# A change to a kernel

A Trainium2 kernel in raw Bass. Each change is traced through the code before it is run; then its result is given, and at the end why.

## The inputs

From the reference program:

~~~python
kernel_name = 'mk_dlrm_tower_d1_rec_r8_170c80'
~~~

The reference program's inputs, by name, type and shape:

~~~text
r_dense_t: float32 [512, 256]
ids: int32 [512, 26]
tbl_0: float32 [1250, 64]
tbl_1: float32 [12500, 64]
tbl_2: float32 [125000, 64]
tbl_3: float32 [12500, 64]
tbl_4: float32 [1250, 64]
tbl_5: float32 [1000, 64]
tbl_6: float32 [12500, 64]
tbl_7: float32 [1250, 64]
tbl_8: float32 [12500, 64]
tbl_9: float32 [125000, 64]
tbl_10: float32 [1000, 64]
tbl_11: float32 [1000, 64]
tbl_12: float32 [1250, 64]
tbl_13: float32 [12500, 64]
tbl_14: float32 [12500, 64]
tbl_15: float32 [12500, 64]
tbl_16: float32 [12500, 64]
tbl_17: float32 [1000, 64]
tbl_18: float32 [1000, 64]
tbl_19: float32 [1250, 64]
tbl_20: float32 [1000, 64]
tbl_21: float32 [125000, 64]
tbl_22: float32 [1000, 64]
tbl_23: float32 [1250, 64]
tbl_24: float32 [1000, 64]
tbl_25: float32 [1000, 64]
W_top1: float32 [768, 512]
b_top1: float32 [512]
W_top2: float32 [512, 256]
b_top2: float32 [256]
W_top3: float32 [256, 1]
L0_rec_Wd: float32 [128, 256]
L0_rec_gd: float32 [128]
L0_rec_bd: float32 [128]
L0_rec_Ws: float32 [128, 64]
L0_rec_gs: float32 [128]
L0_rec_bs: float32 [128]
L0_rec_Wsi: float32 [32, 26]
L0_rec_gsi: float32 [32]
L0_rec_bsi: float32 [32]
L0_rec_Wl: float32 [512, 528]
L0_rec_gl: float32 [512]
L0_rec_bl: float32 [512]
~~~

## The kernel

This version passes the check below. Parts that the changes do not touch are left out, as marked.

~~~python
from contextlib import ExitStack
import concourse.bass as bass
from concourse import mybir
F32 = mybir.dt.float32
I32 = mybir.dt.int32
ALU = mybir.AluOpType
ACT = mybir.ActivationFunctionType
AX = mybir.AxisListType.X
P = 128
BATCH, NSP, DSP = 512, 26, 64
E, PROJ = 128, 32
FLIN, FOUT = 512, 384
DENSE, H1, H2 = 256, 512, 256
EPS = 1e-5
BLOCKS, BU, HS, US = 4, 4, 64, 16
UNITS = BLOCKS * BU
BS = 2 * HS
SLOTS = HS * NSP // P
ALL_SLOTS = BLOCKS * SLOTS
NEW = ((0, 4), (4, 7), (7, 10), (10, 13))
SPAN = 6
KD, KZ, K1, K2 = DENSE // P, FOUT // P, H1 // P, H2 // P
COLS = PROJ + 1
CW = 5
FIRST = [1, 5, 9, 15, 20, 25, 30]
ROWS = [PROJ + 1 - i for i in FIRST]
BASE = [0] + [PROJ + 2 + sum(ROWS[1:q]) for q in range(1, 7)]
KL = BASE[6] + ROWS[6]
EXTRA = PROJ
LAST = BLOCKS - 1
LINEAR = BU + 2
PS = BS // 2
FIRST_IDS = 2 * NEW[0][1]
NA = PROJ + 2
GQ = 8
HD_STEPS = (4, 5, 9, 13)
GROUPS = ((0, 1), (1, 1), (2, 1), (LAST, 2), (LAST, 2))
NG = len(GROUPS)
WIDTHS = (KD * E, E, P, SLOTS * PROJ, SLOTS * SPAN, 1, PROJ, CW * PROJ, CW, 1, CW, 1, CW, 1, 2 * KZ)
SMALL = [sum(WIDTHS[:n]) for n in range(len(WIDTHS) + 1)]
LATE_WIDTHS = (P, H2, H2, H2 // 2, H2 // 2)
LATE = [sum(LATE_WIDTHS[:n]) for n in range(len(LATE_WIDTHS) + 1)]
SP_RELAYS, POOL_RELAYS = (0, 2, 4), (1, 3, 5, 6)
def first_sample(c):
    return P * c // NSP
def pieces(j):
    out = []
    for c in range(SLOTS):
        lo = max(US * j, first_sample(c))
        hi = min(US * j + US - 1, (P * c + P - 1) // NSP)
        if lo <= hi:
            out.append((c, lo, hi + 1))
    return out
def tower(nc, table, ids, small, rows, bs_rows, dense, wl, w1, w2, late, out):
    with ExitStack() as ctx:
        def sb(name, shape, dt=F32):
            return ctx.enter_context(nc.sbuf_tensor(name, shape, dt))
        def ps(name):
            return ctx.enter_context(nc.psum_tensor(name, [P, 512], F32))
        def sem(name):
            return ctx.enter_context(nc.semaphore(name))
# ... lines 62 to 90 left out
        B = sb("B", [P, 2, US * PROJ])
# ... lines 92 to 118 left out
        U = sb("U", [P, 2, US * PROJ])
# ... lines 120 to 123 left out
        T = sb("T", [P, 2, 2, US, 2 + PROJ])
# ... lines 125 to 178 left out
        def zs_of(k):
            b, g = GROUPS[k]
            n = 7 * CW * (BS // g)
            at = max(0, k - LAST) * n
            return Zs[:, b % 2, at:at + n].rearrange("p (c s) -> p c s", s=BS // g)
        def zt_of(k):
            b, g = GROUPS[k]
            n = CW * (BS // g)
            at = max(0, k - LAST) * n
            return Zt[:, b, at:at + n].rearrange("p (c s) -> p c s", s=BS // g)
        def z_places(u, gq):
            k = u // BU if u < BU * LAST else LAST + u % BU // 2
            lo = 2 * US * (u % (BU // GROUPS[k][1])) + GQ * gq
            bank = psZ if u < UNITS - 1 else psU
            return (zs_of(k)[:, 0:COLS, lo:lo + GQ].rearrange("p c s -> p s c"),
                    bank[gq * PROJ:(gq + 1) * PROJ, 0:GQ * COLS].rearrange("p (s c) -> p s c", s=GQ))
        def relay(queue, k, q, landed):
            queue.dma_start(zt_of(k)[BASE[q]:BASE[q] + ROWS[q], :, :],
                            zs_of(k)[FIRST[q] - 1:PROJ, CW * q:CW * (q + 1), :]).then_inc(landed, 16)
        block = ctx.enter_context(nc.Block())
        @block.sync
        def _(sp):
# ... lines 201 to 223 left out
            for k in range(NG):
                n = P // GROUPS[k][1]
                at = k * BS if k < LAST else LAST * BS + (k - LAST) * PS
                sp.wait_ge(y_ready, k + 1)
                sp.dma_start(out[at:at + n, :], y_all[0:n, k:k + 1]).then_inc(d_out, 16)
# ... lines 229 to 248 left out
        def _(pe):
            def transposes(u):
                b, (lo, hi) = u // BU, NEW[u % BU]
                pe.wait_ge(sT_ready, u) if u else pe.wait_ge(wsT_ready, 1)
                for n, c in enumerate(range(lo, hi)):
                    pe.wait_ge(gathered[SLOTS * b + c], 32)
                    mm = pe.transpose(psT[:, n * P:(n + 1) * P], g_sb[:, SLOTS * b + c, :], eye_sb)
                mm.then_inc(tr_done, 1)
            def norms(u):
                lo, hi = NEW[u % BU]
                pe.wait_ge(sT_ready, u + 1)
                if u == 0:
                    pe.wait_ge(gram_ready, 2)
                else:
                    pe.wait_ge(A_mul, u)
                for n in range(hi - lo):
                    mm = pe.matmul(psG[:, n * P:(n + 1) * P], sT[:, u % 2, n * P:(n + 1) * P], gram[:, :],
                                   start=True, stop=True)
                mm.then_inc(G_done, 1)
            def mix(u):
                b, j = u // BU, u % BU
                pe.wait_ge(s_scaled, u + 1)
                if u == 0:
                    pe.wait_ge(wsi_ready, 1)
                    pe.wait_ge(bias_kept, 1)
                else:
                    pe.wait_ge(U_ready, u)
                ps_ = pieces(j)
# ... lines 277 to 282 left out
            def project(u):
                last = u == UNITS - 1
                if last:
                    pe.wait_ge(B_added, 2 * u - 1)
                    pe.matmul(psB[0][:, :].rearrange("p (s j) -> p s j", j=PROJ), bs_sb[0:1, 0:E],
                              wsum[:, :].rearrange("p (o j) -> p o j", o=1).broadcast_to([1, US, PROJ]),
                              start=True, stop=False)
                pe.wait_ge(U_ready, u + 1)
                if u == 0:
                    pe.wait_ge(w_prep, 5)
                else:
                    pe.wait_ge(B_added, 2 * u)
                for h in range(2):
                    pe.matmul(psB[h][:, :], ws_g[h * DSP:(h + 1) * DSP, :], U[h * DSP:(h + 1) * DSP, u % 2, :],
                              start=not (last and h == 0), stop=True).then_inc(B_done, 1)
            def inner(u):
                pe.wait_ge(x_in, u + 1)
                if u == 0:
                    pe.wait_ge(xT_ready, 1)
                elif u == UNITS - 1:
                    pe.wait_ge(U_ready, UNITS)
                else:
                    pe.wait_ge(Z_kept, 4 * u)
                bank = psZ if u < UNITS - 1 else psU
                for quarters in ((0, 1, 2, 3),) if u < UNITS - 1 else ((0, 1), (2, 3)):
                    pe.wait_ge(T_ready, 2 * u + 1 + quarters[-1] // 2)
                    for n in range(GQ):
                        for gq in quarters:
                            h, s = gq // 2, (gq % 2) * GQ + n
                            mm = pe.matmul(bank[gq * PROJ:(gq + 1) * PROJ, n * COLS:(n + 1) * COLS],
                                           T[:, u % 2, h, s, 2:2 + PROJ], T[:, u % 2, h, s, 0:COLS],
                                           start=True, stop=True)
                            if n == GQ - 1:
                                mm.then_inc(Z_done, 1)
            def linear(k, lo=0, hi=CW):
                b, g = GROUPS[k]
                s, w = P // g, FLIN // g
                if lo == 0:
                    if k < LAST:
                        pe.wait_ge(d_zt[k], 7 * 16)
                        if k:
                            pe.wait_ge(h2_added, k)
                        else:
                            pe.wait_ge(x1_ready, 1)
                            pe.wait_ge(m_kept, 1)
                    else:
                        pe.wait_ge(d_zt[k], len(SP_RELAYS) * 16)
                        pe.wait_ge(d_zt_pool[k - LAST], len(POOL_RELAYS) * 16)
                        if k == LAST:
                            pe.wait_ge(sT_ready, UNITS)
                        else:
                            pe.wait_ge(T_ready, 2 * UNITS)
                for jj in range(lo, hi):
                    for n in range(g):
                        mm = pe.matmul(psL[k][n * s:(n + 1) * s, 0:w], zt_of(k)[0:KL, jj, :], wl_g[0:KL, jj, n * w:(n + 1) * w],
                                       start=(jj == 0), stop=(jj == CW - 1))
                if hi == CW:
                    mm.then_inc(W_done, 1)
            def turn_z(k):
                g = GROUPS[k][1]
                pe.wait_ge(zc_ready, k + 1)
                if k < LAST:
                    pe.wait_ge(hd_ready, (2, 3, 4)[k])
                elif k == LAST:
                    pe.wait_ge(A_mul, UNITS)
                for c in range(KZ if g == 1 else 2):
                    mm = pe.transpose(psQ[k][:, c * P:(c + 1) * P], zc[:, c * P:(c + 1) * P], eye_sb)
                mm.then_inc(ztr_done, 1)
            def place(c, g):
                n, tiles = divmod(c, K1 // g)
                return slice(tiles * P + n * (P // g), tiles * P + (n + 1) * (P // g))
            def top1(k, lo=0, hi=KZ):
                g = GROUPS[k][1]
                s, w = P // g, H1 // g
                if lo == 0:
                    pe.wait_ge(zT_ready, k + 1)
                    pe.wait_ge(z_squared, min(k, LAST) + 1)
                    if k == 0:
                        pe.wait_ge(w1_ready, KZ)
                    if k == NG - 1:
                        pe.wait_ge(h2_added, LAST)
                for c in range(lo, hi):
                    for n in range(g):
                        mm = pe.matmul(psF[k][n * s:(n + 1) * s, 0:w], zT[:, place(c, g)],
                                       w1_g[:, c, n * w:(n + 1) * w], start=(c == 0), stop=(c == KZ - 1))
                if hi == KZ:
                    mm.then_inc(h1_done, 1)
            def turn_h(k):
                g = GROUPS[k][1]
                pe.wait_ge(h1_ready, k + 1)
                for c in range(K1 // g):
                    mm = pe.transpose(psR[k][:, c * P:(c + 1) * P], h1[:, c * P:(c + 1) * P], eye_sb)
                mm.then_inc(htr_done, 1)
            def layer2(k):
                g = GROUPS[k][1]
                s, w = P // g, H2 // g
                pe.wait_ge(h1T_ready, k + 1)
                if k == 0:
                    pe.wait_ge(d_w2, 16)
                if k == NG - 1:
                    pe.wait_ge(z_squared, NG)
                for c in range(K1):
                    for n in range(g):
                        mm = pe.matmul(psO[k][n * s:(n + 1) * s, 0:w], h1T[:, place(c, g)],
                                       w2_sb[:, c, n * w:(n + 1) * w], start=(c == 0), stop=(c == K1 - 1))
                mm.then_inc(h2_done, 1)
            def fold(k):
                pe.wait_ge(z_squared, k + 1)
                pe.wait_ge(Z_kept, 4 * UNITS)
                pe.wait_ge(d_late, 16)
                pe.matmul(psS[k][:, 0:1], same_sb, ssq[:, k:k + 1], start=True, stop=True).then_inc(folded, 1)
            def fold_y(k):
                pe.wait_ge(y_summed, k + 1)
                pe.wait_ge(sd_ready, k + 1)
                pe.matmul(psS[k][0:PS, 0:1], same_sb[:, 0:PS], y_part[:, k:k + 1], start=True,
                          stop=True).then_inc(y_folded, 1)
            def dense_part(b):
                if b == 0:
                    pe.wait_ge(d_w1d, 16)
                    pe.wait_ge(bz_ready, 1)
                else:
                    pe.wait_ge(hd_ready, b)
                if b >= 2:
                    pe.wait_ge(h1T_ready, b - 1)
                for k, g, at in ((b, 1, 0),) if b < LAST else ((LAST, 2, 0), (LAST + 1, 2, H1 // 2)):
                    s, w = P // g, H1 // g
                    first = b * P + (k - b) * s
                    for c in range(KD + 1):
                        for n in range(g):
                            mm = pe.matmul(psH[n * s:(n + 1) * s, at:at + w],
                                           dense_sb[:, c, first:first + s] if c < KD else one_r[0:1, 0:s],
                                           w1_sb[:, KZ + c, n * w:(n + 1) * w] if c < KD else bz[0:1, n * w:(n + 1) * w],
                                           start=(c == 0), stop=(c == KD))
                mm.then_inc(hd_done, 1)
            def bias_part():
                pe.wait_ge(d_w1, 16)
                pe.wait_ge(x1_ready, 1)
                for k in range(KZ):
                    pe.matmul(psH[0:1, :], bl_c[:, k:k + 1], w1_sb[:, k, :], start=(k == 0), stop=False)
                pe.matmul(psH[0:1, :], one_r[0:1, 0:1], bs_sb[0:1, E:], start=False, stop=True).then_inc(bz_done, 1)
            def shift_part(lo, hi):
                if lo == 0:
                    pe.wait_ge(am_ready, 1)
                    pe.wait_ge(d_wl, 16)
                for jj in range(lo, hi):
                    mm = pe.matmul(psW[0:NA, :], am[0:KL, jj, :], wl_sb[0:KL, jj, :], start=(jj == 0),
                                   stop=(jj == CW - 1))
                if hi == CW:
                    mm.then_inc(m_done, 1)
            def x_part():
                pe.wait_ge(x_col, 1)
                for s in range(4):
                    mm = pe.transpose(psZ[:, s * P:(s + 1) * P], xn[:, s, :], eye_sb)
                mm.then_inc(x_tr, 1)
            def x_sum():
                pe.matmul(psH[EXTRA:EXTRA + 2, :], ones2[:, :], xT[:, :], start=True, stop=True).then_inc(x1_done, 1)
            pe.wait_ge(d_small, 16)
            pe.wait_ge(w_prep, 2)
            pe.transpose(psT[:, 0:P], ws_c[:, :], eye_sb).then_inc(wsT_done, 1)
            pe.wait_ge(wsT_ready, 1)
            pe.matmul(psG[:, 0:P], wsT[:, :], wsT[:, :], start=True, stop=True).then_inc(gram_done, 1)
            pe.wait_ge(w_prep, 4)
            pe.matmul(psU[0:1, 0:PROJ], sel_sb, wsi_c[:, 0, :], start=True, stop=True).then_inc(wsum_done, 1)
            pe.wait_ge(d_dense, 16)
            for s in range(4):
                for k in range(KD):
                    mm = pe.matmul(psH[:, s * E:(s + 1) * E], dense_sb[:, k, s * P:(s + 1) * P],
                                   wd_sb[:, k, :], start=(k == 0), stop=(k == KD - 1))
            mm.then_inc(x_mul, 1)
            pe.wait_ge(d_bs, 16)
            pe.wait_ge(wsum_ready, 1)
            pe.matmul(psU[:, 0:PROJ], bs_sb[:, 0:E], wsum[:, :], start=True, stop=True).then_inc(bias_done, 1)
            transposes(0)
            norms(0)
            def step(t):
                b, j = (t - LINEAR) // BU, (t - LINEAR) % BU
                late_step = 0 <= b < LAST
                mix(t)
                if t == UNITS - 2:
                    linear(b, 0, 2)
                if t + 1 < UNITS:
                    transposes(t + 1)
                if late_step and j == 1 and t < UNITS - 1:
                    turn_z(b)
                if late_step and j == 2:
                    turn_h(b)
                project(t)
                if t + 1 < UNITS:
                    norms(t + 1)
                else:
                    turn_z(b)
                if t:
                    inner(t - 1)
                if t == 0:
                    x_part()
                if t == 1:
                    shift_part(0, 3)
                if t == 2:
                    shift_part(3, CW)
                    x_sum()
                if t == 3:
                    bias_part()
                if t in HD_STEPS:
                    dense_part(HD_STEPS.index(t))
                if late_step and j == 0:
                    linear(b, 2 if t == UNITS - 2 else 0, CW)
                if late_step and j == 1 and t < UNITS - 1:
                    top1(b)
                if late_step and j == 2:
                    layer2(b)
            for t in range(UNITS):
                step(t)
            top1(LAST - 1, 0, 2)
            inner(UNITS - 1)
            top1(LAST - 1, 2, KZ)
            linear(LAST)
            turn_h(LAST - 1)
            turn_z(LAST)
            layer2(LAST - 1)
            fold(LAST)
            top1(LAST)
            linear(LAST + 1)
            turn_h(LAST)
            turn_z(LAST + 1)
            layer2(LAST)
            top1(LAST + 1)
            fold(LAST + 1)
            fold_y(LAST)
            turn_h(LAST + 1)
            layer2(LAST + 1)
            fold_y(LAST + 1)
        @block.scalar
        def _(act):
            def rows_out(u):
                lo, hi = NEW[u % BU]
                act.wait_ge(tr_done, u + 1)
                if u >= 2:
                    act.wait_ge(G_done, u - 1)
                act.activation(sT[:, u % 2, 0:(hi - lo) * P], psT[:, 0:(hi - lo) * P], ACT.Copy).then_inc(sT_ready, 1)
            def deviation_a(u):
                n = 2 * (NEW[u % BU][1] - NEW[u % BU][0])
                act.wait_ge(A_q, u + 1)
                if u:
                    act.wait_ge(A_r, u)
                act.activation(sdA[:, 0:n], qA[:, 0:n], ACT.Sqrt, bias=eps_c[:, :], scale=1.0 / E).then_inc(A_sd, 1)
            def keep_u(u):
                act.wait_ge(U_done, u + 1)
                if u >= 2:
                    act.wait_ge(B_done, 2 * (u - 1))
                act.activation(U[:, u % 2, :], psU[:, :], ACT.Copy).then_inc(U_ready, 1)
            def squares_b(u, h):
                if u == UNITS - 1 and h == 0:
                    act.wait_ge(B_done, 2 * u + 1)
                    at = psB[0][:, :]
                else:
                    act.wait_ge(B_added, min(2 * u + h + 1, 2 * UNITS - 1))
                    at = B[:, h, :]
                if u:
                    act.wait_ge(B_summed, 2 * (u - 1) + h + 1)
                act.activation(sqB[:, h, :], at, ACT.Square).then_inc(B_squared, 1)
            def deviation_b(u, h):
                act.wait_ge(B_summed, 2 * u + h + 1)
                if u:
                    act.wait_ge(B_recip, 2 * (u - 1) + h + 1)
                act.activation(sdB[:, h, :], ssB[:, h, :], ACT.Sqrt, bias=eps_c[:, :],
                               scale=1.0 / PROJ).then_inc(B_sd, 1)
            def enter_x(u):
                if u == 0:
                    act.wait_ge(xT_ready, 1)
                    act.wait_ge(fills, 2)
                if u >= 2:
                    act.wait_ge(Z_done, 4 * (u - 1))
                act.activation(T[:, u % 2, :, :, 1:2],
                               xT[:, 2 * US * u:2 * US * (u + 1)].rearrange("p (h s o) -> p h s o", h=2, o=1),
                               ACT.Copy).then_inc(x_in, 1)
            def keep_z(u, gq):
                b, j = u // BU, u % BU
                act.wait_ge(Z_done, 4 * u + gq + 1)
                if j == 0 and gq == 0:
                    if b == 0:
                        act.wait_ge(fills, 5)
                    if b >= 2:
                        act.wait_ge(d_zt[b - 2], 7 * 16)
                to, product = z_places(u, gq)
                act.activation(to, product, ACT.Copy).then_inc(Z_kept, 1)
            def keep_zc(k):
                n = FOUT if k < LAST else 2 * P
                act.wait_ge(W_done, k + 1)
                if k:
                    act.wait_ge(ztr_done, k)
                act.activation(zc[:, 0:n], psL[k][:, 0:n], ACT.Copy).then_inc(zc_ready, 1)
            def square_z(k):
                n = FLIN // GROUPS[k][1]
                if k:
                    act.wait_ge(z_squared, k)
                act.activation(z_sq[:, 0:n], psL[k][:, 0:n], ACT.Square,
                               accum_out=ssq[:, k:k + 1]).then_inc(z_squared, 1)
            def keep_zT(k):
                n = FOUT if k < LAST else 2 * P
                act.wait_ge(ztr_done, k + 1)
                if k:
                    act.wait_ge(h1_done, k)
                act.activation(zT[:, 0:n], psQ[k][:, 0:n], ACT.Copy).then_inc(zT_ready, 1)
            def deviation_z(k):
                if k < LAST:
                    act.wait_ge(z_squared, k + 1)
                    at = ssq[:, k:k + 1]
                else:
                    act.wait_ge(folded, k - LAST + 1)
                    at = psS[k][:, 0:1]
                act.activation(sd[:, k:k + 1], at, ACT.Sqrt, bias=eps_c[:, :], scale=1.0 / FLIN).then_inc(sd_ready, 1)
            def relu_h(k):
                n = H1 // GROUPS[k][1]
                act.wait_ge(htr_done, k + 1)
                if k:
                    act.wait_ge(h2_done, k)
                act.activation(h1T[:, 0:n], psR[k][:, 0:n], ACT.Relu).then_inc(h1T_ready, 1)
            def keep_hd(b):
                act.wait_ge(hd_done, b + 1)
                act.activation(hd[:, b, :], psH[:, :], ACT.Copy).then_inc(hd_ready, 1)
            def sum_wl(lo, hi):
                if lo == 0:
                    act.wait_ge(d_wl, 16)
                for jj in range(lo, hi):
                    act.activation(wl_g[:, jj, :], wl_sb[:, jj, :], ACT.Identity,
                                   accum_out=wl_sum[:, jj:jj + 1]).then_inc(wl_summed, 1)
            def scale_wl(lo, hi):
                if lo == 0:
                    act.wait_ge(wl_mean, 1)
                    act.wait_ge(wl_summed, CW)
                for jj in range(lo, hi):
                    act.activation(wl_g[:, jj, :], wl_sb[:, jj, :], ACT.Identity, bias=wl_off[:, jj:jj + 1],
                                   scale=gg[:, jj:jj + 1]).then_inc(wl_scaled, 1)
            act.wait_ge(d_ids, 16)
            act.dma_start(dense_sb[:, :, :], dense).then_inc(d_dense, 16)
            act.dma_start(rows_sb[:, :], rows.broadcast_to([P, rows.shape[1]])).then_inc(d_rows, 16)
            act.dma_start(bs_sb[:, :], bs_rows).then_inc(d_bs, 16)
            act.wait_ge(eps_ready, 1)
            act.activation(first_root[:, :], eps_c[:, :], ACT.Sqrt)
            act.wait_ge(wsT_done, 1)
            act.activation(wsT[:, :], psT[:, 0:P], ACT.Copy).then_inc(wsT_ready, 1)
            act.wait_ge(wsum_done, 1)
            act.activation(wsum[:, :], psU[0:1, 0:PROJ], ACT.Copy).then_inc(wsum_ready, 1)
            act.wait_ge(x_stat, 2)
            act.activation(xsd[:, :], xmv[:, :, 1], ACT.Sqrt, bias=eps_c[:, :]).then_inc(x_sd, 1)
            rows_out(0)
            sum_wl(0, 2)
            deviation_a(0)
            sum_wl(2, CW)
            def step(t):
                b, j = (t - LINEAR) // BU, (t - LINEAR) % BU
                late_step = 0 <= b < LAST
                if late_step and j == 1:
                    keep_zc(b)
                    square_z(b)
                keep_u(t)
                if t + 1 < UNITS:
                    rows_out(t + 1)
                if late_step and j == 1 and t < UNITS - 1:
                    keep_zT(b)
                if late_step and j == 2:
                    relu_h(b)
                if t - 1 in HD_STEPS:
                    keep_hd(HD_STEPS.index(t - 1))
                if t == 4:
                    act.wait_ge(bz_done, 1)
                    act.activation(bz[:, :], psH[0:1, :], ACT.Copy).then_inc(bz_ready, 1)
                squares_b(t, 0)
                squares_b(t, 1)
                if t == 0:
                    act.wait_ge(x_tr, 1)
                    act.activation(xT[:, :], psZ[:, :], ACT.Copy).then_inc(xT_ready, 1)
                enter_x(t)
                if t + 1 < UNITS:
                    deviation_a(t + 1)
                if 0 < t < UNITS - 1:
                    keep_z(t - 1, 0)
                deviation_b(t, 0)
                if t == UNITS - 1:
                    keep_zT(b)
                    deviation_b(t, 1)
                    for gq in range(3):
                        keep_z(t - 1, gq)
                elif t:
                    keep_z(t - 1, 1)
                    keep_z(t - 1, 2)
                    deviation_b(t, 1)
                    keep_z(t - 1, 3)
                else:
                    deviation_b(t, 1)
                if late_step and j == 1 and t < UNITS - 1:
                    deviation_z(b)
                if t == 1:
                    scale_wl(0, 2)
                if t == 2:
                    scale_wl(2, 3)
                if t == 3:
                    act.wait_ge(x1_done, 1)
                    act.wait_ge(fills, 5)
                    act.activation(Zt[EXTRA:EXTRA + 2, 0:LAST, 0:BS],
                                   psH[EXTRA:EXTRA + 2, 0:LAST * BS].rearrange("p (b s) -> p b s", b=LAST),
                                   ACT.Identity, bias=one_row[EXTRA:EXTRA + 2, :])
                    act.activation(Zt[EXTRA:EXTRA + 2, LAST, :].rearrange("p (h c s) -> p h c s", h=2, c=CW)[:, :, 0, :],
                                   psH[EXTRA:EXTRA + 2, LAST * BS:].rearrange("p (h s) -> p h s", h=2),
                                   ACT.Identity, bias=one_row[EXTRA:EXTRA + 2, :]).then_inc(x1_ready, 1)
                    scale_wl(3, CW)
                if t == 4:
                    act.wait_ge(m_shift, 1)
                    act.wait_ge(wl_scaled, CW)
                    act.activation(wl_g[0:NA, 0, :], psW[0:NA, :], ACT.Identity, bias=m_off[0:NA, :],
                                   scale=g_i[0:NA, :]).then_inc(m_kept, 1)
            for t in range(UNITS):
                step(t)
            keep_z(UNITS - 1, 0)
            keep_z(UNITS - 1, 1)
            deviation_z(LAST - 1)
            keep_zc(LAST)
            relu_h(LAST - 1)
            square_z(LAST)
            keep_zT(LAST)
            deviation_z(LAST)
            keep_zc(LAST + 1)
            relu_h(LAST)
            keep_zT(LAST + 1)
            square_z(LAST + 1)
            deviation_z(LAST + 1)
            relu_h(LAST + 1)
        @block.vector
        def _(dve):
            def mult_a(u):
                b, (lo, hi) = u // BU, NEW[u % BU]
                n = hi - lo
                dve.wait_ge(G_done, u + 1)
                dve.tensor_tensor(prod[:, 0:n * P], psG[:, 0:n * P],
                                  g_sb[:, SLOTS * b + lo:SLOTS * b + hi, :].rearrange("p k d -> p (k d)"),
                                  ALU.mult).then_inc(A_mul, 1)
            def sums_a(u):
                n = NEW[u % BU][1] - NEW[u % BU][0]
                dve.wait_ge(A_mul, u + 1)
                dve.tensor_reduce(qA[:, 0:2 * n], prod[:, 0:n * P].rearrange("p (m d) -> p m d", d=DSP), AX,
                                  ALU.add).then_inc(A_sum, 1)
                dve.wait_ge(A_sum, u + 1)
                dve.tensor_scalar(qA[:, 0:2 * n], qA[:, 0:2 * n], 0.0, None, ALU.max).then_inc(A_q, 1)
            def recip_a(u):
                n = NEW[u % BU][1] - NEW[u % BU][0]
                dve.wait_ge(A_sd, u + 1)
                dve.reciprocal(rA[:, 0:2 * n], sdA[:, 0:2 * n]).then_inc(A_r, 1)
            def scale_a(u):
                b, (lo, hi) = u // BU, NEW[u % BU]
                n = hi - lo
                dve.wait_ge(A_r, u + 1)
                s = g_sb[:, SLOTS * b + lo:SLOTS * b + hi, :].rearrange("p k (h d) -> p (k h) d", h=2)
                dve.tensor_tensor(s, s, rA[:, 0:2 * n].rearrange("p (m o) -> p m o", o=1).broadcast_to([P, 2 * n, DSP]),
                                  ALU.mult).then_inc(s_scaled, 1)
            def add_b(u, h):
                dve.wait_ge(B_done, 2 * u + h + 1)
                if u:
                    dve.wait_ge(T_ready, 2 * (u - 1) + h + 1)
                dve.tensor_tensor(B[:, h, :].rearrange("p (s j) -> p s j", j=PROJ),
                                  psB[h][:, :].rearrange("p (s j) -> p s j", j=PROJ),
                                  bias[:, :].rearrange("p (o j) -> p o j", o=1).broadcast_to([P, US, PROJ]),
                                  ALU.add).then_inc(B_added, 1)
            def sums_b(u, h):
                dve.wait_ge(B_squared, 2 * u + h + 1)
                dve.tensor_reduce(ssB[:, h, :], sqB[:, h, :].rearrange("p (s j) -> p s j", j=PROJ), AX,
                                  ALU.add).then_inc(B_summed, 1)
            def recip_b(u, h):
                dve.wait_ge(B_sd, 2 * u + h + 1)
                dve.reciprocal(rB[:, h, :], sdB[:, h, :]).then_inc(B_recip, 1)
            def norm_b(u, h):
                dve.wait_ge(B_recip, 2 * u + h + 1)
                if u >= 2:
                    dve.wait_ge(Z_done, 4 * (u - 1))
                at = psB[0][:, :] if u == UNITS - 1 and h == 0 else B[:, h, :]
                dve.tensor_tensor(T[:, u % 2, h, :, 2:], at.rearrange("p (s j) -> p s j", j=PROJ),
                                  rB[:, h, :].rearrange("p (s o) -> p s o", o=1).broadcast_to([P, US, PROJ]),
                                  ALU.mult).then_inc(T_ready, 1)
            def add_h1(k):
                n = H1 // GROUPS[k][1]
                b, at = GROUPS[k][0], max(0, k - LAST) * n
                dve.wait_ge(sd_ready, k + 1)
                dve.wait_ge(h1_done, k + 1)
                if k < LAST:
                    dve.wait_ge(hd_ready, k + 1)
                else:
                    dve.wait_ge(hd_ready, BLOCKS)
                if k:
                    dve.wait_ge(htr_done, k)
                dve.scalar_tensor_tensor(out=h1[:, 0:n], in0=hd[:, b, at:at + n], scalar=sd[:, k:k + 1],
                                         in1=psF[k][:, 0:n], op0=ALU.mult, op1=ALU.add).then_inc(h1_ready, 1)
                dve.reciprocal(zr[:, k:k + 1], sd[:, k:k + 1]).then_inc(r_ready, 1)
            def add_h2(k):
                n = H2 // GROUPS[k][1]
                b2, w3 = (b2_1, w3_1) if k < LAST else (b2_2, w3_2)
                if k == 0:
                    dve.wait_ge(d_late, 16)
                dve.wait_ge(h2_done, k + 1)
                if k:
                    dve.wait_ge(y_summed, k)
                dve.scalar_tensor_tensor(out=h2[:, 0:n], in0=b2, scalar=sd[:, k:k + 1], in1=psO[k][:, 0:n],
                                         op0=ALU.mult, op1=ALU.add).then_inc(h2_added, 1)
                dve.wait_ge(h2_added, k + 1)
                dve.scalar_tensor_tensor(out=h2w[:, 0:n], in0=h2[:, 0:n], scalar=0.0, in1=w3, op0=ALU.max, op1=ALU.mult,
                                         accum_out=y_part[:, k:k + 1]).then_inc(y_summed, 1)
            def finish_y(k):
                n = P // GROUPS[k][1]
                dve.wait_ge(r_ready, k + 1)
                dve.wait_ge(y_summed, k + 1)
                at = y_part[:, k:k + 1]
                if k >= LAST:
                    dve.wait_ge(y_folded, k - LAST + 1)
                    at = psS[k][0:n, 0:1]
                dve.tensor_tensor(y_all[0:n, k:k + 1], at, zr[0:n, k:k + 1], ALU.mult).then_inc(y_ready, 1)
            dve.memset(eps_c[:, :], EPS).then_inc(eps_ready, 1)
            dve.memset(ones2[:, 0:1], 1.0).then_inc(fills, 1)
            dve.memset(T[:, :, :, :, 0:1], 1.0).then_inc(fills, 1)
            dve.memset(Zs[:, :, COLS * BS:], 0.0).then_inc(fills, 1)
            dve.memset(ones2[:, 1:2], 0.0)
            dve.memset(gram[:, :], 0.0)
            dve.memset(one_r[:, :], 1.0).then_inc(fills, 1)
            dve.memset(Zt[EXTRA:EXTRA + 32, :, :], 0.0).then_inc(fills, 1)
            dve.wait_ge(d_more, 16)
            dve.tensor_tensor(row_id[:, FIRST_IDS:], more_ids[:, 0, :], more_ids[:, 1, :],
                              ALU.add).then_inc(more_added, 1)
            dve.wait_ge(d_small, 16)
            dve.tensor_reduce(ws_mean[:, :], ws_sb, AX, ALU.add).then_inc(w_prep, 1)
            dve.wait_ge(w_prep, 1)
            dve.scalar_tensor_tensor(out=ws_c[:, :], in0=ws_mean[:, :].broadcast_to([P, E]), scalar=-1.0 / E,
                                     in1=ws_sb, op0=ALU.mult, op1=ALU.add).then_inc(w_prep, 1)
            wsi = wsi_f.rearrange("p (c j) -> p c j", c=SLOTS)
            dve.tensor_reduce(wsi_sum[:, :], wsi, AX, ALU.add).then_inc(w_prep, 1)
            dve.wait_ge(w_prep, 3)
            dve.scalar_tensor_tensor(
                out=wsi_c[:, :, :], scalar=-1.0 / PROJ, in1=wsi, op0=ALU.mult, op1=ALU.add,
                in0=wsi_sum[:, :].rearrange("p (c o) -> p c o", o=1).broadcast_to([P, SLOTS, PROJ]),
            ).then_inc(w_prep, 1)
            mask = mask_f.rearrange("p (c w) -> p c w", c=SLOTS)
            def spread(c):
                return dve.tensor_tensor(
                    wsi_x[:, c, :, :], wsi_c[:, c:c + 1, :].broadcast_to([P, SPAN, PROJ]),
                    mask[:, c, :].rearrange("p (w o) -> p w o", o=1).broadcast_to([P, SPAN, PROJ]), ALU.mult)
            dve.wait_ge(w_prep, 4)
            for c in range(4):
                spread(c)
            dve.wait_ge(gram_done, 1)
            for h in range(2):
                hs = slice(h * DSP, (h + 1) * DSP)
                dve.tensor_copy(gram[hs, hs], psG[hs, hs]).then_inc(gram_ready, 1)
            for c in range(4, SLOTS):
                last = spread(c)
            last.then_inc(wsi_ready, 1)
            dve.wait_ge(d_rows, 16)
            dve.tensor_tensor(ws_g[:, :], ws_c[:, :], gs_b, ALU.mult).then_inc(w_prep, 1)
            dve.wait_ge(x_mul, 1)
            for s in range(4):
                last = dve.bn_stats(xstat[:, s, :], psH[:, s * E:(s + 1) * E])
            last.then_inc(x_stat, 1)
            dve.wait_ge(x_stat, 1)
            for s in range(4):
                last = dve.bn_aggr(xmv[:, s, :], xstat[:, s, :])
            last.then_inc(x_stat, 1)
            dve.wait_ge(bias_done, 1)
            dve.tensor_copy(bias[:, :], psU[:, 0:PROJ]).then_inc(bias_kept, 1)
            dve.wait_ge(x_sd, 1)
            dve.reciprocal(xr[:, :], xsd[:, :]).then_inc(x_stat, 1)
            dve.wait_ge(x_stat, 3)
            for s in range(4):
                last = dve.tensor_scalar(xn[:, s, :], psH[:, s * E:(s + 1) * E], xmv[:, s, 0:1], xr[:, s:s + 1],
                                         ALU.subtract, ALU.mult)
            last.then_inc(x_stat, 1)
            mult_a(0)
            sums_a(0)
            recip_a(0)
            scale_a(0)
            dve.wait_ge(x_stat, 4)
            dve.tensor_tensor(xn[:, :, :], xn[:, :, :],
                              gd_b.rearrange("p (o e) -> p o e", o=1).broadcast_to([P, 4, E]), ALU.mult).then_inc(x_stat, 1)
            dve.wait_ge(x_stat, 5)
            dve.tensor_tensor(xn[:, :, :], xn[:, :, :],
                              bd_b.rearrange("p (o e) -> p o e", o=1).broadcast_to([P, 4, E]), ALU.add).then_inc(x_col, 1)
            one_j3 = one_j.rearrange("p (c j) -> p c j", c=CW)
            dve.tensor_scalar(gg[:, :], g_j, g_i, None, ALU.mult).then_inc(am_prep, 1)
            dve.tensor_scalar(dj[:, :, :], one_j3, b_i, None, ALU.mult).then_inc(am_prep, 1)
            def step(t):
                b, j = (t - LINEAR) // BU, (t - LINEAR) % BU
                late_step = 0 <= b < LAST
                if late_step and j == 2:
                    add_h1(b)
                if late_step and j == 3:
                    add_h2(b)
                    finish_y(b)
                if t == 3:
                    dve.wait_ge(m_done, 1)
                    dve.bn_stats(mstat[0:NA, :], psW[0:NA, :]).then_inc(m_prep, 1)
                    dve.wait_ge(m_prep, 1)
                    dve.bn_aggr(mmv[0:NA, :], mstat[0:NA, :]).then_inc(m_prep, 1)
                    dve.wait_ge(m_prep, 2)
                    dve.tensor_scalar(m_off[0:NA, :], mmv[0:NA, 0:1], -1.0, g_i[0:NA, :], ALU.mult,
                                      ALU.mult).then_inc(m_shift, 1)
                if t < UNITS - 1:
                    add_b(t, 0)
                add_b(t, 1)
                if t + 1 < UNITS:
                    mult_a(t + 1)
                    sums_a(t + 1)
                sums_b(t, 0)
                if t + 1 < UNITS:
                    recip_a(t + 1)
                    scale_a(t + 1)
                sums_b(t, 1)
                recip_b(t, 0)
                norm_b(t, 0)
                recip_b(t, 1)
                norm_b(t, 1)
                if t == 0:
                    dve.tensor_scalar(am[:, :, PROJ], at_x, b_i, None, ALU.mult)
                    dve.tensor_scalar(am[:, :, PROJ + 1], b_j, b_i, float(E), ALU.mult, ALU.mult)
                    dve.wait_ge(am_prep, 2)
                    for jj in range(CW):
                        last = dve.scalar_tensor_tensor(out=am[:, jj, 0:PROJ], in0=one_i, scalar=b_j[:, jj:jj + 1],
                                                        in1=dj[:, jj, :], op0=ALU.mult, op1=ALU.add)
                    last.then_inc(am_ready, 1)
                    dve.wait_ge(wl_summed, CW)
                    dve.scalar_tensor_tensor(out=wl_off[:, :], in0=wl_sum[:, :], scalar=-1.0 / FLIN, in1=gg[:, :],
                                             op0=ALU.mult, op1=ALU.mult).then_inc(wl_mean, 1)
                if 3 <= t < 3 + KZ:
                    k = t - 3
                    if k == 0:
                        dve.wait_ge(d_w1, 16)
                    dve.tensor_scalar(w1_g[:, k, :], w1_sb[:, k, :], gl_c[:, k:k + 1], None, ALU.mult).then_inc(w1_ready, 1)
            for t in range(UNITS):
                step(t)
            for u, gq in ((UNITS - 2, 3), (UNITS - 1, 2), (UNITS - 1, 3)):
                dve.wait_ge(Z_done, 4 * u + gq + 1)
                to, product = z_places(u, gq)
                dve.tensor_copy(to, product).then_inc(Z_kept, 1)
            add_h1(LAST - 1)
            add_h2(LAST - 1)
            finish_y(LAST - 1)
            add_h1(LAST)
            add_h2(LAST)
            finish_y(LAST)
            add_h1(LAST + 1)
            add_h2(LAST + 1)
            finish_y(LAST + 1)
def kernel(**inputs):
    import numpy as np
    import concourse.bacc as bacc
    from concourse.bass_utils import run_bass_kernel_spmd
    x = {k: np.asarray(v) for k, v in inputs.items()}
    tables = [x[f"tbl_{n}"] for n in range(NSP)]
    def chunks(a):
        a = a.reshape(BLOCKS, BU, 2, US, NSP).transpose(0, 2, 1, 3, 4).reshape(BLOCKS, 2, SLOTS, P)
        return np.ascontiguousarray(a.transpose(3, 0, 2, 1).reshape(P, 2 * ALL_SLOTS))
    def on_partitions(a):
        return np.ascontiguousarray(a.reshape(-1, P, a.shape[1]).transpose(1, 0, 2))
    def full(a):
        return np.concatenate([a, np.zeros((P - a.shape[0], a.shape[1]), a.dtype)])
    starts = np.cumsum([0] + [t.shape[0] for t in tables[:-1]]).astype(np.int32)
    r = np.arange(SLOTS * P).reshape(SLOTS, P)
    wsi = x["L0_rec_Wsi"].T[r % NSP].transpose(1, 0, 2).reshape(P, SLOTS * PROJ)
    base = np.array([first_sample(c) for c in range(SLOTS)])[:, None]
    mask = (r // NSP - base)[:, :, None] == np.arange(SPAN)
    mask = mask.transpose(1, 0, 2).reshape(P, SLOTS * SPAN).astype(np.float32)
    sel = np.zeros((P, 1), np.float32)
    sel[:NSP, 0] = 1.0
    row_of = np.zeros(P, np.int64)
    col_of = np.full((P, CW), COLS + 1, np.int64)
    for q in range(7):
        for n in range(ROWS[q]):
            row_of[BASE[q] + n] = FIRST[q] + n
            col_of[BASE[q] + n] = np.arange(CW * q, CW * (q + 1))
    i = np.broadcast_to(row_of[:, None], (P, CW))
    j = col_of - 1
    pair = (j >= 1) & (j < i)
    x_pair = (col_of == 1) & (i >= 1)
    none = PROJ * (PROJ + 1) // 2
    at = np.where(pair | x_pair, i * (i - 1) // 2 + j, none)
    wl = x["L0_rec_Wl"].T
    wl = np.concatenate([wl, np.zeros((1, FLIN), wl.dtype)])[at]
    gsi = np.concatenate([np.ones(1, np.float32), x["L0_rec_gsi"]])
    bsi = np.concatenate([np.zeros(1, np.float32), x["L0_rec_bsi"]])
    g_i, b_i = gsi[row_of][:, None], bsi[row_of][:, None]
    g_j, b_j = gsi[np.where(pair, j, 0)], bsi[np.where(pair, j, 0)]
    one_i = (row_of[:, None] == np.arange(1, PROJ + 1)).astype(np.float32)
    one_j = (np.where(pair, j, 0)[:, :, None] == np.arange(1, PROJ + 1)).astype(np.float32).reshape(P, CW * PROJ)
    one_row = np.zeros((P, 1), np.float32)
    one_row[EXTRA + 1] = 1.0
    w1 = x["W_top1"]
    cols = np.concatenate([x["L0_rec_gl"][:FOUT].reshape(KZ, P), x["L0_rec_bl"][:FOUT].reshape(KZ, P)]).T
    same = (np.arange(P)[:, None] % PS == np.arange(P) % PS).astype(np.float32)
    ends = [np.repeat(v.reshape(g, H2 // g), P // g, axis=0) for g in (1, 2)
            for v in (x["b_top2"].reshape(-1), x["W_top3"].reshape(-1))]
    ws2 = np.concatenate([x["L0_rec_Ws"].T, x["L0_rec_Ws"].T])
    arrays = {
        "table": np.concatenate(tables, axis=0),
        "ids": np.concatenate([a[:, lo:hi] for lo, hi in ((0, FIRST_IDS), (FIRST_IDS, 2 * ALL_SLOTS))
                               for a in (chunks(x["ids"]), chunks(np.broadcast_to(starts, (BATCH, NSP))))], axis=1),
        "small": np.concatenate([
            on_partitions(x["L0_rec_Wd"].T).reshape(P, KD * E), ws2, np.eye(P, dtype=np.float32), wsi, mask, sel,
# ... lines 983 to 992 left out
    args = [nc.dram_tensor(f"in_{n}", a.shape, mybir.dt.from_np(a.dtype), kind="ExternalInput").ap()
            for n, a in arrays.items()]
    out = nc.dram_tensor("out_y", (BATCH, 1), F32, kind="ExternalOutput").ap()
# ... lines 996 to 999 left out
~~~

## The check

Each version is built for the chip and then run in the instruction-level simulator with its race detector on. The run must end, and the outputs must be finite and agree with the reference within bounds. A version can fail by a data race, a semaphore race, a deadlock, NaN or inf, wrong values, a read of memory that it has not written, or a refusal by the build. The simulator fills memory that was never written with NaN and refuses most reads of bytes that still belong to an earlier tile.

## Change 1, to the kernel above

~~~diff
--- before.py
+++ after.py
@@ -454,6 +454,7 @@
             pe.matmul(psU[:, 0:PROJ], bs_sb[:, 0:E], wsum[:, :], start=True, stop=True).then_inc(bias_done, 1)
             transposes(0)
             norms(0)
+            transposes(1)
             def step(t):
                 b, j = (t - LINEAR) // BU, (t - LINEAR) % BU
                 late_step = 0 <= b < LAST
@@ -461,15 +462,13 @@
                 if t == UNITS - 2:
                     linear(b, 0, 2)
                 if t + 1 < UNITS:
-                    transposes(t + 1)
+                    norms(t + 1)
                 if late_step and j == 1 and t < UNITS - 1:
                     turn_z(b)
                 if late_step and j == 2:
                     turn_h(b)
                 project(t)
-                if t + 1 < UNITS:
-                    norms(t + 1)
-                else:
+                if t + 1 == UNITS:
                     turn_z(b)
                 if t:
                     inner(t - 1)
@@ -490,6 +489,8 @@
                     top1(b)
                 if late_step and j == 2:
                     layer2(b)
+                if t + 2 < UNITS:
+                    transposes(t + 2)
             for t in range(UNITS):
                 step(t)
             top1(LAST - 1, 0, 2)
@@ -628,6 +629,7 @@
             rows_out(0)
             sum_wl(0, 2)
             deviation_a(0)
+            rows_out(1)
             sum_wl(2, CW)
             def step(t):
                 b, j = (t - LINEAR) // BU, (t - LINEAR) % BU
@@ -636,8 +638,6 @@
                     keep_zc(b)
                     square_z(b)
                 keep_u(t)
-                if t + 1 < UNITS:
-                    rows_out(t + 1)
                 if late_step and j == 1 and t < UNITS - 1:
                     keep_zT(b)
                 if late_step and j == 2:
@@ -647,14 +647,14 @@
                 if t == 4:
                     act.wait_ge(bz_done, 1)
                     act.activation(bz[:, :], psH[0:1, :], ACT.Copy).then_inc(bz_ready, 1)
+                if t + 1 < UNITS:
+                    deviation_a(t + 1)
                 squares_b(t, 0)
                 squares_b(t, 1)
                 if t == 0:
                     act.wait_ge(x_tr, 1)
                     act.activation(xT[:, :], psZ[:, :], ACT.Copy).then_inc(xT_ready, 1)
                 enter_x(t)
-                if t + 1 < UNITS:
-                    deviation_a(t + 1)
                 if 0 < t < UNITS - 1:
                     keep_z(t - 1, 0)
                 deviation_b(t, 0)
@@ -672,6 +672,8 @@
                     deviation_b(t, 1)
                 if late_step and j == 1 and t < UNITS - 1:
                     deviation_z(b)
+                if t + 2 < UNITS:
+                    rows_out(t + 2)
                 if t == 1:
                     scale_wl(0, 2)
                 if t == 2:
@@ -879,16 +881,16 @@
                     dve.wait_ge(m_prep, 2)
                     dve.tensor_scalar(m_off[0:NA, :], mmv[0:NA, 0:1], -1.0, g_i[0:NA, :], ALU.mult,
                                       ALU.mult).then_inc(m_shift, 1)
+                if t + 1 < UNITS:
+                    mult_a(t + 1)
+                    sums_a(t + 1)
                 if t < UNITS - 1:
                     add_b(t, 0)
                 add_b(t, 1)
                 if t + 1 < UNITS:
-                    mult_a(t + 1)
-                    sums_a(t + 1)
-                sums_b(t, 0)
-                if t + 1 < UNITS:
                     recip_a(t + 1)
                     scale_a(t + 1)
+                sums_b(t, 0)
                 sums_b(t, 1)
                 recip_b(t, 0)
                 norm_b(t, 0)
~~~

### Trace

1. The hunks, in order.
- PE prologue: `transposes(1)` added after `norms(0)` (psT, `sT_ready`, `gathered`, `tr_done`).
- PE step: `norms(t + 1)` replaces `transposes(t + 1)` after `mix(t)` (psG, sT, `G_done`). After `project(t)` only the last-trip `turn_z(b)` stays.
- PE step end: `transposes(t + 2)` added.
- ACT prologue: `rows_out(1)` added between `deviation_a(0)` and `sum_wl(2, CW)`.
- ACT step: `rows_out(t + 1)` removed after `keep_u(t)`; `deviation_a(t + 1)` moved before `squares_b` (qA, sdA); `rows_out(t + 2)` added after `deviation_z(b)` and before `if t == 1: scale_wl`.
- DVE step: `mult_a`/`sums_a(t + 1)` moved before `add_b`; `recip_a`/`scale_a(t + 1)` moved before `sums_b(t, 0)`.

2. Prologue. Is psT free for `transposes(1)`? It waits `sT_ready` 1, given by `rows_out(0)`, which waits `tr_done` 1. `rows_out(1)` waits `tr_done` 2 and fills sT half 1. Before it, ACT's `deviation_a(0)` needs `A_q` 1 from `sums_a(0)`, which needs `G_done` 1 from `norms(0)`, ahead of `transposes(1)` on PE. No cycle here.

3. Buffer reuse in sT and psG. `rows_out(u)` for u >= 2 waits `G_done` u-1, so `norms(u-2)` has finished with that half: for u=2, `G_done` 1; for u=15, `G_done` 14. `norms(t+1)` waits `sT_ready` t+2 and `A_mul` t+1, so psG has been read by `mult_a(t)`. psT: `transposes(u)` waits `sT_ready` u. Last trip: `transposes(15)` comes in step 13, and `linear(LAST)` still waits `sT_ready` 16. These orders hold.

4. The A chain on DVE and ACT. Could `sums_a(t+1)` overwrite qA while `deviation_a(t)` reads it? `recip_a(t)`, one step earlier on DVE, waited `A_sd` t+1, so that read has ended. sdA: `deviation_a(t+1)` waits `A_r` t+1. prod: `sums_a(t)` waited on `A_sum` before `mult_a(t+1)`. Each reuse is ordered by a counted wait.

5. Does the new A/B interleaving close a cycle in step t? DVE `mult_a(t+1)` needs `G_done` t+2 from PE's `norms(t+1)`, which precedes `project(t)` and needs only earlier ACT and DVE work. ACT `keep_u(t)` needs `mix(t)`; `deviation_a(t+1)` then needs `A_q`. DVE `add_b(t)` needs `project(t)`, which needs `U_ready` t+1. `recip_a(t+1)` needs `A_sd`, before ACT's `squares_b`. At j=2, `relu_h` needs `turn_h`, which needs `add_h1` at the head of the DVE step. No cycle among these. Part of `mix` is left out; its printed waits are `s_scaled` t+1 and `U_ready` t.

6. `rows_out(t + 2)` stands in ACT program order ahead of the `t == 1..4` work, while `transposes(t + 2)` stands last in the PE step. Does any PE work before it need ACT work after `rows_out(t + 2)`? t=0: `x_part` needs `x_col` from DVE; fine. t=1: `shift_part(0, 3)` waits `am_ready` and `d_wl`; neither comes from ACT's tail. t=2: `x_sum` reads xT, ready since step 0.

7. t=3. PE runs `bias_part()`, whose second wait is `pe.wait_ge(x1_ready, 1)`, before `transposes(5)` at the step's end. The printed increment of `x1_ready` is ACT's second Zt activation under `if t == 3`, now placed after `rows_out(5)`. `rows_out(5)` opens with `act.wait_ge(tr_done, 6)`. `tr_done` rises once per `transposes`; calls 0 to 4 give 5 (prologue 0 and 1, steps 0 to 2 giving 2, 3, 4). The sixth comes only from `transposes(5)`, behind `bias_part`.

8. Is another route available? ACT's queue is strict FIFO and PE keeps its matmuls in program order, as the Trainium skill's TensorE page states, with reordering limited to weight loads. So ACT sits at `tr_done` 6, PE at `x1_ready` 1, and neither increment can issue. Previously `rows_out(4)` in step 3 needed `transposes(4)`, issued right after `mix(3)`, ahead of `bias_part`.

9. Other spots: t=4 `dense_part(0)` needs `bz_ready`, placed before `rows_out(6)` on ACT; `m_kept` at t=4 is needed only by `linear(0)` at t=6. Neither adds a cycle.

10. Weighing: the memory orders in steps 2 to 5 hold, and the circular wait of step 7 is met on every schedule at the fourth trip, before any output. The forecast is a hang between ACT and PE.

Verdict before the run: it deadlocks (chance of passing: 2 in 100).

### Result

The version deadlocked.

~~~text
DeadlockException: Deadlock detected!
simulate(): machine quiescent with 24 timeline(s) still parked — deadlock:
  Core 0: ACT waits for PE, PE waits for ACT.
  Core 0: ACT is stuck at I-1748 (EventSemaphore, just before kernel.py:522): tr_done (Sem201) is 5 and must be >= 6. PE I-695 (Matmult, kernel.py:255) would add 1, but comes 7 instructions after I-685, where PE is stuck; 10 more instructions would add to it.
  Core 0: PE is stuck at I-685 (Matmult, kernel.py:421): x1_ready (Sem186) is 0 and must be >= 1. ACT I-1753 (Activation, kernel.py:687) would add 1, but comes 4 instructions after I-1748, where ACT is stuck.
  Core 0: SP is stuck at I-66 (EventSemaphore, just before kernel.py:196): Z_kept (Sem220) is 12 and must be >= 16. ACT I-1773 (Activa
~~~

## Trying a fix

Step 7 found this. ACT's I-1748 is `rows_out(5)` waiting for `tr_done` 6 with the count at 5; PE's I-685 is `bias_part` waiting for `x1_ready` 1 with the count at 0. The SP line, cut off in the message, is downstream: `Z_kept` is 12 of 16.

~~~diff
--- before.py
+++ after.py
@@ -673,6 +673,4 @@
                 if late_step and j == 1 and t < UNITS - 1:
                     deviation_z(b)
-                if t + 2 < UNITS:
-                    rows_out(t + 2)
                 if t == 1:
                     scale_wl(0, 2)
@@ -694,4 +692,6 @@
                     act.activation(wl_g[0:NA, 0, :], psW[0:NA, :], ACT.Identity, bias=m_off[0:NA, :],
                                    scale=g_i[0:NA, :]).then_inc(m_kept, 1)
+                if t + 2 < UNITS:
+                    rows_out(t + 2)
             for t in range(UNITS):
                 step(t)
~~~

ACT now issues `x1_ready` before `rows_out(5)`, so `bias_part` and then `transposes(5)` can run. The work moved ahead needs only `x1_done` from PE step 2, `wl_mean` from DVE step 0 and `m_shift` from DVE step 3, none behind a later `rows_out`. `norms(t + 1)` still finds its rows from the preceding ACT step, and no count changes. The remaining risk is a bank or buffer order in left-out lines that the first hang hid. Chance of passing: 90 in 100.

The patched version passed the check.

The pass confirms that the fourth trip's circular wait is gone and that the check finds no second fault behind it. The patch cures it and keeps the change's A and B reordering, giving up `rows_out(t + 2)` before the conditional work. `transposes(t + 2)` ahead of `bias_part` is an untried alternative. The forecast's "needs only" omits `act.wait_ge(fills, 5)`, whose increments come from the head of DVE's program, and the waits on ACT's own `wl_summed` and `wl_scaled`; in the first trip, `norms(1)` reads rows from ACT's prologue. The patched version was not run on a chip.

## Why change 1 failed

The deciding rule comes from the code's waits and program order: an engine's increment cannot stand behind a wait whose own producer needs that increment first. By the Trainium skill's TensorE page, ScalarE's queue is strict FIFO and TensorE reorders only weight loads, so a chip would hang too.

The trace in hindsight. Step 7 decided it, and step 8 rightly shuts the other routes.

Step 6 is false in part: "ahead of the `t == 1..4` work". The `bz` activation under `if t == 4` stands before `rows_out(t + 2)`, as step 9 says correctly.

The patched version keeps the moved A and B work of steps 2 to 5 and passes, which settles those memory and cycle doubts for the simulator. Step 5 leaned on `mix`, partly left out, and said so. Its list of the printed waits is false for the first trip: `mix(0)` waits for `wsi_ready` and `bias_kept` in place of `U_ready`, and both come from DVE's prologue.

To carry over. When a wait or its producer is moved past other work on its engine, list the increments that the waiting engine issues after the wait, and check in every special step whether the producer's engine needs one of them, directly or through a third engine, before it reaches the producer.
